# Reordered per-item work in the attention pipeline: query/key normalisation and residual moved earlier on VectorE, query/key transposes moved ahead of the score matmuls on TensorE

A Trainium2 kernel in raw Bass, reviewed for correctness before it was run.

## The reference

~~~python
import numpy as np
import jax
import jax.numpy as jnp
def _softmax(x, axis=-1):
    return jax.nn.softmax(x, axis=axis)
def _gelu(x):
    return jax.nn.gelu(x, approximate=True)
def _silu(x):
    return jax.nn.silu(x)
def _sigmoid(x):
    return jax.nn.sigmoid(x)
def _layernorm(x, axis=-1, eps=1e-05):
    m = jnp.mean(x, axis=axis, keepdims=True)
    v = jnp.var(x, axis=axis, keepdims=True)
    return (x - m) / jnp.sqrt(v + eps)
def _scatter_add(tgt, idx, src, axis=0):
    return tgt.at[idx].add(src)
def _segment_sum(src, seg, n):
    return jax.ops.segment_sum(src, seg, n)
kernel_name = 'mk_cond_resid_d2_seqx_r8_08b205'
def setup_inputs(seed: int=0):
    np.random.seed(seed)
    _w = jnp.asarray
    def _rec_inputs():
        import jax
        import jax.numpy as jnp
        _rk = jax.random.key(seed)
        x = -0.0003929 + 0.9999 * jax.random.normal(jax.random.fold_in(_rk, 1), (128, 32, 256), jnp.float32)
        _lenS = 32 - jax.random.randint(jax.random.fold_in(_rk, 7), (128,), 0, max(1, 32 // 4) + 1, jnp.int32)
        _lenS2 = 32 - jax.random.randint(jax.random.fold_in(_rk, 8), (128,), 0, max(1, 32 // 4) + 1, jnp.int32)
        cond_2048 = 0.00782532 + 1.00527 * jax.random.normal(jax.random.fold_in(_rk, 11), (128, 256), jnp.float32)
        return (x, cond_2048)
    x, cond_2048 = _rec_inputs()
    def _L0_cond_setup():
        import jax, jax.numpy as jnp
        import numpy as np
        HEADS = 16
        EPS = 1e-06
        def _rms_norm(x, g):
            xf = x.astype(jnp.float32)
            y = xf * jax.lax.rsqrt(jnp.mean(xf * xf, axis=-1, keepdims=True) + EPS)
            return y.astype(x.dtype) * g
        key = jax.random.key(seed)
        ks = jax.random.split(key, 6)
        b, n, dim, emb_dim = (4, 256, 256, 256)
        d_head = dim // HEADS
        return {'x': jax.random.normal(ks[0], (b, n, dim), jnp.float32), 'emb': jax.random.normal(ks[1], (b, 1, emb_dim), jnp.float32), 'W_emb': jax.random.normal(ks[2], (emb_dim, 2 * dim), jnp.float32) * emb_dim ** (-0.5), 'b_emb': jnp.zeros((2 * dim,), jnp.float32), 'g_norm': jnp.ones((dim,), jnp.float32), 'W_qkv': jax.random.normal(ks[3], (dim, 3 * dim), jnp.float32) * dim ** (-0.5), 'g_q': jnp.ones((d_head,), jnp.float32), 'g_k': jnp.ones((d_head,), jnp.float32), 'W_out': jax.random.normal(ks[4], (dim, dim), jnp.float32) * dim ** (-0.5)}
    _L0_cond_all = _L0_cond_setup()
    _L0_cond_in = {k: v for k, v in _L0_cond_all.items() if k in ('W_emb', 'b_emb', 'g_norm', 'W_qkv', 'g_q', 'g_k', 'W_out')}
    del _L0_cond_all
    def _L1_cond_setup():
        import jax, jax.numpy as jnp
        import numpy as np
        B, T, D = (16, 128, 256)
        key = jax.random.key(seed)
        k0, k1, k2, k3 = jax.random.split(key, 4)
        scale = 1.0 / np.sqrt(D)
        return {'initial_state': jax.random.normal(k0, (B, D), jnp.float32), 'inputs': jax.random.normal(k1, (B, T, D), jnp.float32), 'W_ih': jax.random.normal(k2, (D, 3 * D), jnp.float32) * scale, 'W_hh': jax.random.normal(k3, (D, 3 * D), jnp.float32) * scale, 'b_ih': jnp.zeros((3 * D,), jnp.float32), 'b_hh': jnp.zeros((3 * D,), jnp.float32)}
    _L1_cond_all = _L1_cond_setup()
    _L1_cond_in = {k: v for k, v in _L1_cond_all.items() if k in ('W_ih', 'W_hh', 'b_ih', 'b_hh')}
    del _L1_cond_all
    return {'x': x, 'cond_2048': cond_2048, 'L0_cond_W_emb': _L0_cond_in['W_emb'], 'L0_cond_b_emb': _L0_cond_in['b_emb'], 'L0_cond_g_norm': _L0_cond_in['g_norm'], 'L0_cond_W_qkv': _L0_cond_in['W_qkv'], 'L0_cond_g_q': _L0_cond_in['g_q'], 'L0_cond_g_k': _L0_cond_in['g_k'], 'L0_cond_W_out': _L0_cond_in['W_out'], 'L1_cond_W_ih': _L1_cond_in['W_ih'], 'L1_cond_W_hh': _L1_cond_in['W_hh'], 'L1_cond_b_ih': _L1_cond_in['b_ih'], 'L1_cond_b_hh': _L1_cond_in['b_hh']}
def reference(x, cond_2048, L0_cond_W_emb, L0_cond_b_emb, L0_cond_g_norm, L0_cond_W_qkv, L0_cond_g_q, L0_cond_g_k, L0_cond_W_out, L1_cond_W_ih, L1_cond_W_hh, L1_cond_b_ih, L1_cond_b_hh):
    import jax
    import jax.numpy as jnp
    def _L0_cond_ref(x, emb, W_emb, b_emb, g_norm, W_qkv, g_q, g_k, W_out):
        import jax, jax.numpy as jnp
        import numpy as np
        HEADS = 16
        EPS = 1e-06
        def _rms_norm(x, g):
            xf = x.astype(jnp.float32)
            y = xf * jax.lax.rsqrt(jnp.mean(xf * xf, axis=-1, keepdims=True) + EPS)
            return y.astype(x.dtype) * g
        b, n, dim = x.shape
        h = HEADS
        d = dim // h
        scale_shift = emb @ W_emb + b_emb
        scale, shift = jnp.split(scale_shift, 2, axis=-1)
        xn = _rms_norm(x, g_norm) * (1.0 + scale) + shift
        qkv = xn @ W_qkv
        qkv = qkv.reshape(b, n, 3, h, d)
        q, k, v = jnp.moveaxis(qkv, 2, 0)
        q = jnp.swapaxes(q, 1, 2)
        k = jnp.swapaxes(k, 1, 2)
        v = jnp.swapaxes(v, 1, 2)
        q = _rms_norm(q, g_q)
        k = _rms_norm(k, g_k)
        logits = jnp.einsum('bhqd,bhkd->bhqk', q, k) * d ** (-0.5)
        attn = jax.nn.softmax(logits, axis=-1)
        o = jnp.einsum('bhqk,bhkd->bhqd', attn, v)
        o = jnp.swapaxes(o, 1, 2).reshape(b, n, dim)
        return o + o @ W_out
    def _L1_cond_ref(initial_state, inputs, W_ih, W_hh, b_ih, b_hh):
        import jax, jax.numpy as jnp
        import numpy as np
        B, T, D = (16, 128, 256)
        def cell(h, x):
            gi = x @ W_ih + b_ih
            gh = h @ W_hh + b_hh
            i_r, i_z, i_n = jnp.split(gi, 3, axis=-1)
            h_r, h_z, h_n = jnp.split(gh, 3, axis=-1)
            r = jax.nn.sigmoid(i_r + h_r)
            z = jax.nn.sigmoid(i_z + h_z)
            n = jnp.tanh(i_n + r * h_n)
            h_new = (1.0 - z) * n + z * h
            return (h_new, h_new)
        xs = jnp.swapaxes(inputs, 0, 1)
        _, hs = jax.lax.scan(cell, initial_state, xs)
        return jnp.swapaxes(hs, 0, 1)
    x = x + _L0_cond_ref(x, cond_2048[:, None, :], L0_cond_W_emb, L0_cond_b_emb, L0_cond_g_norm, L0_cond_W_qkv, L0_cond_g_q, L0_cond_g_k, L0_cond_W_out)
    x = x + _L1_cond_ref(cond_2048, x, L1_cond_W_ih, L1_cond_W_hh, L1_cond_b_ih, L1_cond_b_hh)
    return x
_drawn_inputs = setup_inputs
def setup_inputs(seed=0):
    import zlib
    import numpy as np
    out = dict(_drawn_inputs(seed))
    spreads = {'L0_cond_b_emb': (0.0, 0.1),
     'L0_cond_g_norm': (1.0, 0.2),
     'L0_cond_g_q': (1.0, 0.2),
     'L0_cond_g_k': (1.0, 0.2),
     'L1_cond_b_ih': (0.0, 0.318),
     'L1_cond_b_hh': (0.0, 0.46)}
    factors = {}
    for name, (base, spread) in spreads.items():
        noise = np.random.default_rng([zlib.crc32(name.encode()), seed]).standard_normal(out[name].shape)
        drawn = base * np.exp(spread * noise) if base else spread * noise
        out[name] = jnp.asarray(drawn.astype(out[name].dtype))
    for name, factor in factors.items():
        out[name] = (out[name] * factor).astype(out[name].dtype)
    return out
~~~

## The kernel before

This version passed the check below.

Parts that the change does not touch are left out, as marked.

~~~python
from contextlib import ExitStack
import concourse.bass as bass
from concourse import mybir
F32 = mybir.dt.float32
F32R = mybir.dt.float32r
ALU = mybir.AluOpType
ACT = mybir.ActivationFunctionType
AX_X = mybir.AxisListType.X
P = 128
B, T, D = 128, 32, 256
HEADS, DH = 16, 16
KC = D // P
GB = P // T
NG = B // GB
HC = HEADS // KC
PB = 32
NB = P // PB
BANK = 512
VW = DH + 1
RMS_EPS = 1e-6
LAG_X = 0
LAG_HAT = 1
LAG_MOD = 2
LAG_QK = 3
LAG_V = LAG_QKT = 4
LAG_KEYS = 5
LAG_S = 6
LAG_PV = 7
LAG_OUT = 8
LAG_X2T = 9
UNROLL = 4
FIRST_NORMED = 4
FIRST_LOOPED = 12
def adaptive_attention_gru(
    nc: bass.Bass, x, cond, w_emb, b_emb, g_norm, w_qkv, g_q, g_k, w_out, w_ih, w_hh, b_ih, b_hh, out,
):
    ctx = ExitStack()
    with ctx:
        def sb(name, shape, dt=F32):
            return ctx.enter_context(nc.sbuf_tensor(name, shape, dt))
        def bank(name):
            return ctx.enter_context(nc.psum_tensor(name, [P, BANK], F32))
        def sem(name):
            return ctx.enter_context(nc.semaphore(name))
# ... lines 45 to 79 left out
        NS = 2 * HEADS + 1
# ... lines 81 to 92 left out
        KD, KM = 2 * 2 * 2 * D, 2 * 2 * D
# ... lines 94 to 124 left out
        p_s = ctx.enter_context(nc.psum_tensor("bank3", [P, 2 * BANK], F32))
# ... lines 126 to 219 left out
        def later(g, n):
            return not isinstance(g, int) or g >= n
        def spread(g, slot):
            return (g - slot) * (8 * NB) + 16 * NB
        def pipeline(eng, body, last):
            for i in range(FIRST_LOOPED):
                body(i - i % UNROLL, i % UNROLL)
# ... lines 227 to 229 left out
            for i in range(NG, last + 1):
                body(i - i % UNROLL, i % UNROLL)
        def draining(base, u):
            return isinstance(base, int) and base + u >= NG + LAG_QKT
        def filling(base, u):
# ... lines 235 to 259 left out
        R_COL, Z_COL, IN_COL, HN_COL, SPARE_COL = 0, 2 * B, 0, 2 * B, 3 * B
        block = ctx.enter_context(nc.Block())
        @block.sync
        def _(sp):
# ... lines 264 to 272 left out
            for row, gain in ((18, g_q), (19, g_k)):
                sp.dma_start(vec_rows[row:row + 1, :].rearrange("o (h d) -> o h d", d=DH),
                             gain.unsqueeze(0).unsqueeze(0).broadcast_to([1, HC, DH])).then_inc(vec_loaded, 16)
            load_x(1)
            sp.dma_start(stage_wo[:, :, :], w_out.rearrange("(c p) n -> p c n", p=P)).then_inc(wo_loaded, 16)
# ... lines 278 to 285 left out
            def body(base, u):
                g = group(base, u, LAG_KEYS)
                if g is not None:
                    slot = (u - LAG_KEYS) % 2
                    sp.wait_ge(k_masked_ready, g + 1)
                    for n in range(NB):
                        rows = slice(PB * n, PB * n + PB)
                        sp.dma_start(k_diag[rows, slot, n % 2, :, :, :].rearrange("p r j k -> p (r j k)"),
                                     k_masked[rows, slot, :, :].rearrange("p r f -> p (r f)"))\
                          .then_inc(k_diag_ready[slot], 16)
                v = group(base, u, LAG_V)
                if v is not None:
# ... lines 298 to 316 left out
        def _(pool):
            pool.memset(ident[:, :], 0.0).then_inc(ident_zero, 1)
            pool.wait_ge(ident_zero, 1)
            pool.affine_select(out=ident[:, :], in_=ident[:, :], compare_op=ALU.not_equal, fill=1.0, base=0,
                               pattern=[[-1, P]], channel_multiplier=1).then_inc(ident_ready, 1)
            def body(base, u):
                k = group(base, u, LAG_KEYS)
                if k is not None:
                    slot = (u - LAG_KEYS) % 2
                    pool.wait_ge(qkT_ready, k + 1)
                    if later(k, 2):
                        pool.wait_ge(k_diag_ready[slot], spread(k - 2, slot))
                    if isinstance(k, int) and k == 0:
                        pool.wait_ge(vec_ready, 3)
                    pool.tensor_tensor(k_masked[:, slot, :, :],
                                       qkT[:, slot, D:2 * D].unsqueeze(1).broadcast_to([P, 2, D]),
                                       gqk_parity[:, :].unsqueeze(2).broadcast_to([P, 2, D]),
                                       ALU.mult).then_inc(k_masked_ready, 1)
                g = group(base, u, LAG_MOD)
                if g is not None:
# ... lines 337 to 364 left out
                if n is not None:
# ... lines 366 to 368 left out
                    pool.wait_ge(rs0_ready, n + 1)
                    pool.tensor_tensor(a, y0, y0, ALU.mult).then_inc(newton_step, 1)
                    pool.wait_ge(newton_step, 3 * n + 1)
                    pool.tensor_tensor(b, a, ms4[:, nslot, lo:hi], ALU.mult).then_inc(newton_step, 1)
                    pool.wait_ge(newton_step, 3 * n + 2)
                    pool.tensor_tensor(a, threes[:, lo:hi], b, ALU.subtract).then_inc(newton_step, 1)
                    pool.wait_ge(newton_step, 3 * n + 3)
                    pool.tensor_tensor(rs[:, nslot, lo:hi], a, y0, ALU.mult).then_inc(rs_ready, 1)
            pool.memset(threes[:, :], 3.0).then_inc(threes_ready, 1)
            pool.memset(v_rows[:, :, :, DH:VW], 1.0).then_inc(ones_ready, 1)
            pool.memset(v_diag[:, :, :, :, :], 0.0).then_inc(ones_ready, 1)
            pool.wait_ge(threes_ready, 1)
            pool.wait_ge(ones_ready, 2)
            first = [norm_first[:, i, :] for i in range(7)]
            pool.wait_ge(rs0_ready, LAG_QK)
            pool.tensor_tensor(first[4], first[3], first[3], ALU.mult).then_inc(newton_step, LAG_QK)
            pool.wait_ge(newton_step, LAG_QK)
            pool.tensor_tensor(first[5], first[4], first[1], ALU.mult).then_inc(newton_step, LAG_QK)
            pool.wait_ge(newton_step, 2 * LAG_QK)
            pool.tensor_tensor(first[4], threes[:, 0:FIRST_NORMED], first[5], ALU.subtract).then_inc(newton_step, LAG_QK)
            pool.wait_ge(newton_step, 3 * LAG_QK)
            pool.tensor_tensor(first[6], first[4], first[3], ALU.mult).then_inc(rs_ready, LAG_QK)
            pipeline(pool, body, NG - 1 + LAG_OUT)
            pool.wait_ge(x2T_ready, NG)
# ... lines 393 to 398 left out
            def step(base, s):
                t = base + s
                for c in range(KC):
                    pool.wait_ge(z_ready[c], t + 1)
                    pool.tensor_tensor(zh[:, c, :], z_g[:, c, :], h[:, (s + 1) % 2, c, :],
                                       ALU.mult).then_inc(zh_ready[c], 1)
                pool.wait_ge(h_ready[0], t + 1)
                pool.wait_ge(h_ready[1], t + 1)
# ... lines 407 to 415 left out
        def _(act):
# ... lines 417 to 422 left out
            for n in range(FIRST_NORMED):
                if n >= 1:
                    act.wait_ge(ssx_ready, n)
                act.activation(square_x[:, :], x_in[:, n, :], ACT.Square, scale=(DH / D) ** 0.5,
                               accum_out=norm_first[:, 0, n:n + 1]).then_inc(ssx_ready, 1)
            act.wait_ge(ms4_ready, LAG_QK)
            act.activation(norm_first[:, 2, :], norm_first[:, 1, :], ACT.Ln).then_inc(ln_ready, LAG_QK)
            act.wait_ge(ln_ready, LAG_QK)
            act.activation(norm_first[:, 3, :], norm_first[:, 2, :], ACT.Exp, scale=-0.5).then_inc(rs0_ready, LAG_QK)
            def vectors_and_projection_weights():
                act.wait_ge(vec_ps, 1)
# ... lines 434 to 446 left out
            def body(base, u):
# ... lines 448 to 462 left out
                if g is not None:
                    slot = (u - LAG_PV) % 2
                    act.wait_ge(logits_ready, g + 1)
                    act.activation(logits[:, slot, :], logits[:, slot, :], ACT.Exp).then_inc(probs_ready, 1)
                if draining(base, u) and draining(base, u - 1):
# ... lines 468 to 478 left out
                if g is not None:
                    act.wait_ge(qk_ps, g + 1)
                    act.activation(square_qk[:, :], p_qk[(u - LAG_QK) % 2][:, :], ACT.Square).then_inc(sq_ready, 1)
                g = group(base, u, LAG_OUT)
                if g is not None:
# ... lines 484 to 491 left out
                if v is not None:
# ... lines 493 to 495 left out
                    if later(v, 2):
                        act.wait_ge(v_diag_ready[(u - LAG_V) % 2], spread(v - 2, (u - LAG_V) % 2))
                d = group(base, u, LAG_X2T)
                if d is not None and not draining(base, u):
                    act.wait_ge(x2T_ps, d + 1)
                if v is not None:
                    act.copy(v_rows[:, (u - LAG_V) % 2, :, 0:DH],
                             p_v.rearrange("p (h d) -> p h d", h=HEADS)).then_inc(v_ready, 1)
                if not draining(base, u):
                    result(d)
                x_hat = group(base, u, LAG_HAT)
                if x_hat is not None:
                    first = isinstance(x_hat, int) and x_hat < FIRST_NORMED
                    act.wait_ge(rs_ready, LAG_QK if first else x_hat + 1)
                    if later(x_hat, 2):
                        act.wait_ge(xT_ps, x_hat - 1)
                if not filling(base, u):
                    input_high_part(m, (u - LAG_MOD) % 2)
                if x_hat is not None:
                    slot = (u - LAG_HAT) % 2
                    act.activation(xhat[:, slot, :], x_in[:, x_hat, :], ACT.Copy,
                                   scale=norm_first[:, 6, x_hat:x_hat + 1] if first else rs[:, slot, NS - 1:NS])\
                       .then_inc(xhat_ready, 1)
                n = norm_item(base, u)
                if n is not None:
# ... lines 521 to 524 left out
                    act.activation(rs0[:, nslot, lo:hi], ln_ms[:, nslot, lo:hi], ACT.Exp,
                                   scale=-0.5).then_inc(rs0_ready, 1)
                g = group(base, u, LAG_QKT)
                if g is not None:
                    slot = (u - LAG_QKT) % 2
                    act.wait_ge(qkT_ps, g + 1)
                    if later(g, 2):
                        act.wait_ge(k_masked_ready, g - 1)
                    act.copy(qkT[:, slot, :], p_qkT[:, :]).then_inc(qkT_ready, 1)
                if isinstance(base, int) and base + u == 0:
                    vectors_and_projection_weights()
# ... lines 536 to 563 left out
        def _(dve):
            dve.memset(operands[:, 0:KD], 0.0).then_inc(k_diag_clear, 1)
            dve.wait_ge(ident_ready, 1)
            dve.tensor_reduce(head_rows[:, :], ident[:, :].rearrange("p (h d) -> p h d", d=DH),
                              AX_X, ALU.add).then_inc(parity_step, 1)
            dve.wait_ge(parity_step, 1)
            dve.tensor_reduce(parity[:, :], head_rows[:, :].rearrange("p (n r) -> p r n", r=2),
                              AX_X, ALU.add).then_inc(parity_step, 1)
            dve.wait_ge(ssx_ready, FIRST_NORMED)
            dve.tensor_scalar(norm_first[:, 1, :], norm_first[:, 0, :], 4.0 / DH, 4.0 * RMS_EPS,
                              ALU.mult, ALU.add).then_inc(ms4_ready, LAG_QK)
            def modulation():
                dve.wait_ge(vec_cols_ready, 1)
                dve.scalar_tensor_tensor(out=gqk[:, :], in0=gq_col, scalar=DH ** -0.5, in1=gk_col,
                                         op0=ALU.mult, op1=ALU.mult).then_inc(vec_ready, 1)
                dve.wait_ge(parity_step, 2)
                dve.wait_ge(vec_ready, 1)
                dve.tensor_scalar(gqk_parity[:, :], parity[:, :], gqk[:, 0:1], None, ALU.mult).then_inc(vec_ready, 1)
                dve.tensor_scalar(bemb1[:, :], bemb[:, 0:KC], 1.0, None, ALU.add).then_inc(vec_ready, 1)
                dve.wait_ge(emb_ps, 1)
                dve.wait_ge(vec_ready, 3)
                for c in range(KC):
                    dve.tensor_scalar(mod_scale[:, c, :, :].rearrange("p g b -> p (g b)"), p_s[:, c * B:c * B + B],
                                      bemb1[:, c:c + 1], gnorm[:, c:c + 1], ALU.add, ALU.mult)
                for c in range(KC):
                    last = dve.tensor_scalar(mod_shift[:, c, :, :].rearrange("p g b -> p (g b)"),
                                             p_s[:, (KC + c) * B:(KC + c) * B + B], bemb[:, KC + c:KC + c + 1], None,
                                             ALU.add)
                last.then_inc(mod_ready, 1)
            def projection_weights():
                dve.wait_ge(wqkv_hi_ready, 1)
                dve.tensor_tensor(wqkv_lo[:, :, :], stage_w[:, :, :], wqkv_hi[:, :, :].bitcast(F32),
                                  ALU.subtract).then_inc(wqkv_ready, 1)
            def output_weights():
                dve.wait_ge(wo_loaded, 16)
                dve.wait_ge(ident_ready, 1)
                for c in range(KC):
                    last = dve.tensor_tensor(stage_wo[:, c, c * P:c * P + P], stage_wo[:, c, c * P:c * P + P],
                                             ident[:, :], ALU.add)
                last.then_inc(wo_sum, 1)
                dve.wait_ge(wo_sum, 1)
                dve.tensor_copy(wo_hi[:, :, :], stage_wo[:, :, :]).then_inc(wo_hi_ready, 1)
                dve.wait_ge(wo_hi_ready, 1)
                dve.tensor_tensor(wo_lo[:, :, :], stage_wo[:, :, :], wo_hi[:, :, :].bitcast(F32),
                                  ALU.subtract).then_inc(wo_ready, 1)
            def gru_biases():
                dve.tensor_tensor(bsum[:, :], bih[:, 0:2 * KC], bhh[:, 0:2 * KC], ALU.add).then_inc(gru_bias, 1)
                dve.wait_ge(gru_bias, 1)
                dve.tensor_scalar(bneg[:, :], bsum[:, :], -1.0, None, ALU.mult).then_inc(gru_bias_ready, 1)
            def residual(o, slot):
                if o is not None:
                    dve.wait_ge(w_ps, o + 1)
                    if later(o, 2):
                        dve.wait_ge(x2T_ps, o - 1)
                    dve.tensor_tensor(x2[:, slot, :], p_w, x_in[:, o, :], ALU.add).then_inc(x2_ready, 1)
            def body(base, u):
                o = group(base, u, LAG_OUT)
                if o is not None:
                    slot = (u - LAG_OUT) % 2
                    o_heads = p_o[:, 0:GB * HEADS // 4 * VW].rearrange("p (n f) -> p n f", f=VW)
                    dve.wait_ge(o_ps, o + 1)
                    dve.reciprocal(inv_sum[:, slot, :], o_heads[:, :, DH]).then_inc(inv_ready, 1)
                if not draining(base, u):
                    residual(group(base, u, LAG_OUT + 1), (u - LAG_OUT - 1) % 2)
                if o is not None:
                    dve.wait_ge(inv_ready, o + 1)
                    dve.tensor_tensor(o_sb[:, slot, :].rearrange("p (n d) -> p n d", d=DH), o_heads[:, :, 0:DH],
                                      inv_sum[:, slot, :].unsqueeze(2).broadcast_to([P, HEADS, DH]),
                                      ALU.mult).then_inc(o_ready, 1)
                g = group(base, u, LAG_PV)
                if g is not None:
                    slot = (u - LAG_PV) % 2
                    dve.wait_ge(probs_ready, g + 1)
                    if later(g, 2):
                        dve.wait_ge(o_ps, g - 1)
                    dve.transpose(probsT[:, slot, :, :].rearrange("p h q -> p (h q)"), logits[:, slot, :])\
                       .then_inc(probsT_ready, 1)
                if o is not None:
                    slot = (u - LAG_OUT) % 2
                    dve.wait_ge(o_ready, o + 1)
                    if later(o, 2):
                        dve.wait_ge(oT_lo_ready, o - 1)
                    dve.transpose(oT[:, slot, :], o_sb[:, slot, :]).then_inc(oT_ready, 1)
                if draining(base, u):
                    residual(group(base, u, LAG_OUT + 1), (u - LAG_OUT - 1) % 2)
                if draining(base, u) and base + u - NG - LAG_QKT < KC:
                    c = base + u - NG - LAG_QKT
                    dve.wait_ge(wih_hi_ready, 1)
                    dve.tensor_tensor(wih_lo[:, c, :], stage_w[:, c, :], wih_hi[:, c, :].bitcast(F32),
                                      ALU.subtract).then_inc(wih_ready, 1)
                g = group(base, u, LAG_MOD)
                if g is not None:
                    slot = (u - LAG_MOD) % 2
                    dve.wait_ge(xT_ps, g + 1)
                    if isinstance(g, int) and g == 0:
                        dve.wait_ge(mod_ready, 1)
                    if later(g, 2):
                        dve.wait_ge(xn_ready, g - 1)
                    dve.tensor_tensor(xmod[:, slot, :].rearrange("p (c b t) -> p c b t", c=KC, b=GB),
                                      p_xT.rearrange("p (c b t) -> p c b t", c=KC, b=GB),
                                      mod_scale[:, :, g, :].unsqueeze(3).broadcast_to([P, KC, GB, T]),
                                      ALU.mult).then_inc(xmod_ready, 1)
                g = group(base, u, LAG_QKT)
                if g is not None:
                    slot = (u - LAG_QKT) % 2
                    dve.wait_ge(rs_ready, g + LAG_QK + 1)
                    if later(g, 2):
                        dve.wait_ge(qkT_ps, g - 1)
                    dve.tensor_tensor(qkn[:, slot, :].rearrange("p (h d) -> p h d", d=DH),
                                      p_qk[slot][:, :].rearrange("p (h d) -> p h d", d=DH),
                                      rs[:, (u - 1) % 2, 0:2 * HEADS].unsqueeze(2).broadcast_to([P, 2 * HEADS, DH]),
                                      ALU.mult).then_inc(qkn_ready, 1)
                g = group(base, u, LAG_QK)
                nslot = u % 2
                if g is not None:
                    dve.wait_ge(sq_ready, g + 1)
                    dve.tensor_reduce(ss[:, nslot, 0:2 * HEADS],
                                      square_qk[:, :].rearrange("p (h d) -> p h d", d=DH),
                                      AX_X, ALU.add).then_inc(ssqk_ready, 1)
                n = norm_item(base, u)
                if n is not None:
                    lo, hi = norm_columns(n)
                    dve.wait_ge(ssqk_ready, g + 1)
                    if hi == NS:
                        dve.wait_ge(ssx_ready, n + 1)
                    dve.tensor_scalar(ms4[:, nslot, lo:hi], ss[:, nslot, lo:hi], 4.0 / DH, 4.0 * RMS_EPS,
                                      ALU.mult, ALU.add).then_inc(ms4_ready, 1)
                g = group(base, u, LAG_S)
                if g is not None:
                    slot = (u - LAG_S) % 2
                    dve.wait_ge(s_ps, g + 1)
                    dve.tensor_reduce(row_max[:, slot, :].rearrange("p (i h) -> p i h", i=2), s_heads, AX_X,
                                      ALU.max).then_inc(max_ready, 1)
                if g is not None:
                    slot = (u - LAG_S) % 2
                    dve.wait_ge(max_ready, g + 1)
                    if later(g, 2):
                        dve.wait_ge(probsT_ready, g - 1)
                    dve.tensor_tensor(logits[:, slot, :].rearrange("p (i h k) -> p i h k", i=2, k=T), s_heads,
                                      row_max[:, slot, :].rearrange("p (i h) -> p i h", i=2).unsqueeze(3)
                                      .broadcast_to([P, 2, HEADS // 2, T]),
                                      ALU.subtract).then_inc(logits_ready, 1)
                if isinstance(base, int) and base + u == LAG_X:
                    modulation()
                if isinstance(base, int) and base + u == LAG_MOD:
                    projection_weights()
                if isinstance(base, int) and base + u == LAG_V:
                    gru_biases()
                    output_weights()
            pipeline(dve, body, NG + LAG_OUT)
            dve.wait_ge(pair_hi_ready, 1)
            dve.tensor_tensor(pair_lo[:, 0, :, :], x2T_pair(0), pair_hi[:, 0, :, :].bitcast(F32),
                              ALU.subtract).then_inc(pair_lo_ready, 1)
            def store_step(t, s, pair_slot):
                dve.wait_ge(y_ps, t + 1)
                if s % 2 == 0 and later(t, 4):
                    dve.wait_ge(out_done[s // 2], (t - s) * 4)
                for c in range(KC):
                    last = dve.tensor_copy(y_out[:, s // 2, s % 2, c * P:c * P + P],
                                           gru_bank(pair_slot, c, 1)[:, SPARE_COL:SPARE_COL + P])
                last.then_inc(y_ready, 1)
            def step(base, s):
                t = base + s
                pair_slot, e = s // 2, s % 2
                for c in range(KC):
                    xnh = gru_bank(pair_slot, c, 1)
                    dve.wait_ge(r_ready[c], t + 1)
                    dve.scalar_tensor_tensor(out=rh[:, c, :], in0=xnh[:, HN_COL:HN_COL + B],
                                             scalar=bhh[:, 2 * KC + c:2 * KC + c + 1], in1=r_g[:, c, :],
                                             op0=ALU.add, op1=ALU.mult).then_inc(rh_ready[c], 1)
                    dve.wait_ge(rh_ready[c], t + 1)
                    dve.tensor_tensor(npre[:, c, :], xnh[:, IN_COL + e * B:IN_COL + e * B + B], rh[:, c, :],
# ... lines 736 to 738 left out
                    dve.wait_ge(n_ready[c], t + 1)
                    dve.tensor_tensor(zn[:, c, :], omz[:, c, :], n_g[:, c, :], ALU.mult).then_inc(zn_ready[c], 1)
                    dve.wait_ge(zn_ready[c], t + 1)
                    dve.wait_ge(zh_ready[c], t + 1)
# ... lines 743 to 748 left out
        def _(pe):
            def products(dst, hi, lo, whi, wlo, start=True):
                terms = [(a[c], w[c]) for c in range(KC) for a, w in ((hi, whi), (hi, wlo), (lo, whi))]
                for i, (a, w) in enumerate(terms):
                    last = pe.matmul(dst, a, w, start=start and i == 0, stop=i == len(terms) - 1,
                                     skip_group_check=True)
                return last
            pe.wait_ge(ident_ready, 1)
            pe.wait_ge(cond_loaded, 16)
            for c in range(KC):
                last = pe.transpose(p_w[:, c * B:c * B + B], cond_sb[:, c * P:c * P + P], ident[:, :])
            last.then_inc(condT_ps, 1)
            pe.wait_ge(condT_ready, 1)
            pe.wait_ge(emb_loaded, 16)
            for m in range(2 * KC):
                for c in range(KC):
                    last = pe.matmul(p_s[:, m * B:m * B + B], w_emb_sb[:, c, m * P:m * P + P], h[:, 1, c, :],
                                     start=c == 0, stop=c == KC - 1)
            last.then_inc(emb_ps, 1)
            pe.wait_ge(vec_loaded, 16 * 6)
            pe.transpose(p_o[:, 0:20], vec_rows[:, :], ident[0:20, 0:20]).then_inc(vec_ps, 1)
            def projection_input(u, lag):
                slot = (u - lag) % 2
# ... lines 772 to 783 left out
            def state_gates(s, c, k, opens=False):
# ... lines 785 to 787 left out
                for name, dst in (("z", rz[:, Z_COL + e * B:Z_COL + e * B + B]), ("n", xnh[:, HN_COL:HN_COL + B]),
                                  ("r", rz[:, R_COL + e * B:R_COL + e * B + B])):
                    last = pe.matmul(dst, gate(w_hh_sb, name, c)[k], moving,
                                     start=k == 0 and (name == "n" or opens and name == "z"), stop=k == KC - 1,
                                     skip_group_check=True)
                return last
            def first_input_gates(c):
                gates = [(name, gru_bank(0, c, part)[:, col:col + 2 * B])
# ... lines 796 to 803 left out
                for name, dst in gates:
                    for k in range(KC):
                        last = pe.matmul(dst, gate(wih_hi, name, c)[k], pair_lo[:, 0, k, :], start=False,
                                         stop=k == KC - 1, skip_group_check=True)
                return last
            def query_key_products(base, u):
                g = group(base, u, LAG_QK)
                if g is not None:
                    pe.wait_ge(xn_lo_ready, g + 1)
                    if isinstance(g, int) and g == 0:
                        pe.wait_ge(wqkv_ready, 1)
                    if later(g, 2):
                        pe.wait_ge(qkn_ready, g - 1)
                    hi, lo = projection_input(u, LAG_QK)
                    products(p_qk[(u - LAG_QK) % 2][:, :], hi, lo, [wqkv_hi[:, c, 0:2 * D] for c in range(KC)],
                             [wqkv_lo[:, c, 0:2 * D] for c in range(KC)]).then_inc(qk_ps, 1)
            def input_transposes(base, u):
                g = group(base, u, LAG_MOD)
                if g is not None:
# ... lines 823 to 828 left out
                    for c in range(KC):
                        last = pe.transpose(p_xT[:, c * P:c * P + P], xhat[:, (u - LAG_MOD) % 2, c * P:c * P + P],
                                            ident[:, :])
                    last.then_inc(xT_ps, 1)
            FIRST_GATES = (((0, 0),), ((0, 1),), (), ((1, 0),), ((1, 1),))
            def result_transposes(base, u):
                d = group(base, u, LAG_X2T)
                if d is not None:
# ... lines 837 to 839 left out
                    for c in range(KC):
                        last = pe.transpose(p_x2T[:, c * P:c * P + P], x2[:, (u - LAG_X2T) % 2, c * P:c * P + P],
                                            ident[:, :])
                    last.then_inc(x2T_ps, 1)
            def output_projection(base, u):
                g = group(base, u, LAG_OUT)
                if g is not None:
                    slot = (u - LAG_OUT) % 2
                    pe.wait_ge(oT_lo_ready, g + 1)
                    m = group(base, u, LAG_MOD)
# ... lines 850 to 857 left out
                             [wo_hi[:, c, :] for c in range(KC)], [wo_lo[:, c, :] for c in range(KC)])\
                        .then_inc(w_ps, 1)
            def value_products(base, u):
                g = group(base, u, LAG_PV)
                if g is not None:
                    pe.wait_ge(probsT_ready, g + 1)
                    pe.wait_ge(v_diag_ready[(u - LAG_PV) % 2], spread(g, (u - LAG_PV) % 2))
                    if later(g, 1):
                        pe.wait_ge(o_ready, g)
                    for hq in range(HEADS // 4):
                        for j in range(4):
                            c, e = hq // 2, hq % 2
                            head = HC * c + 2 * j + e
                            column = HC * (j // 2) + NB * c + 2 * e + j % 2
                            dst = p_o[32 * j:32 * j + 32, 0:GB * HEADS // 4 * VW]\
                                .rearrange("p (b n f) -> p b n f", b=GB, f=VW)[:, :, hq, :]
                            last = pe.matmul(dst, probsT[:, (u - LAG_PV) % 2, column, :],
                                             v_diag[:, (u - LAG_PV) % 4, :, head, :], start=True, stop=True)
                    last.then_inc(o_ps, 1)
            def body(base, u):
                if filling(base, u):
                    input_transposes(base, u)
                    query_key_products(base, u)
                else:
                    query_key_products(base, u)
                    input_transposes(base, u)
                g = group(base, u, LAG_V)
                if not isinstance(base, int):
                    pe.wait_ge(v_ready, g)
                elif base + u > LAG_V:
                    pe.wait_ge(v_ready, min(base + u - LAG_V, NG))
                if not draining(base, u):
                    result_transposes(base, u)
                if g is not None:
                    hi, lo = projection_input(u, LAG_V)
                    products(p_v, hi, lo, [wqkv_hi[:, c, 2 * D:3 * D] for c in range(KC)],
                             [wqkv_lo[:, c, 2 * D:3 * D] for c in range(KC)]).then_inc(v_ps, 1)
                if draining(base, u) and FIRST_GATES[base + u - NG - LAG_QKT]:
                    pe.wait_ge(hh_loaded, 16)
                    pe.wait_ge(qkT_ready, NG)
                    pe.wait_ge(qkn_ready, NG)
                    if base + u >= NG + LAG_S:
                        pe.wait_ge(logits_ready, NG)
                    for c, k in FIRST_GATES[base + u - NG - LAG_QKT]:
                        state_gates(0, c, k, opens=True)
                g = group(base, u, LAG_S)
                if g is not None:
                    slot = (u - LAG_S) % 2
                    pe.wait_ge(ident_ready, 1)
                    pe.wait_ge(k_diag_ready[slot], spread(g, slot))
                    if later(g, 1):
                        pe.wait_ge(logits_ready, g)
                    for c in range(KC):
                        for b in range(GB):
                            for i in range(2):
                                rows = slice(2 * PB * i, 2 * PB * i + 2 * PB)
                                last = pe.matmul(s_tiles[i][T * b:T * b + T, c * P:c * P + P]
                                                 .rearrange("p (r n k) -> p n r k", r=2, k=T),
                                                 qkT[rows, slot, c * P + T * b:c * P + T * b + T],
                                                 k_diag[rows, slot, :, :, GB * c + b, :], start=True, stop=True)
                    last.then_inc(s_ps, 1)
                g = group(base, u, LAG_QKT)
                if g is not None:
                    slot = (u - LAG_QKT) % 2
                    pe.wait_ge(qkn_ready, g + 1)
                    if later(g, 1):
                        pe.wait_ge(qkT_ready, g)
                    for m in range(2 * KC):
                        last = pe.transpose(p_qkT[:, m * P:m * P + P], qkn[:, slot, m * P:m * P + P], ident[:, :])
                    last.then_inc(qkT_ps, 1)
                value_products(base, u)
                if draining(base, u):
                    result_transposes(base, u)
                output_projection(base, u)
            pipeline(pe, body, NG - 1 + LAG_X2T)
            def output_transposes(t, s, slot):
                pe.wait_ge(yT_ready, t + 1)
                if later(t, 1):
                    pe.wait_ge(y_ready, t)
                for c in range(KC):
                    last = pe.transpose(gru_bank(slot, c, 1)[:, SPARE_COL:SPARE_COL + P], yT[:, s % 2, c, :],
                                        ident[:, :])
                last.then_inc(y_ps, 1)
            pe.wait_ge(x2T_ready, NG)
            pe.wait_ge(wih_ready, KC)
            for c in range(KC):
                first_input_gates(c).then_inc(gates_ps[c], 1)
            def step(base, s):
                t = base + s
                slot, e = s // 2, s % 2
                if later(t, 1):
                    pe.wait_ge(h_ready[0], t)
                    state_gates(s, 0, 0)
                    pe.wait_ge(h_ready[1], t)
                    state_gates(s, 0, 1).then_inc(gates_ps[0], 1)
                    output_transposes(t - 1, (s - 1) % 4, 1 - slot)
                    state_gates(s, 1, 0)
                    state_gates(s, 1, 1).then_inc(gates_ps[1], 1)
                if has_pair(base, s // 2 + 1):
                    pe.wait_ge(pair_lo_ready, pair_index(base, s // 2 + 1) + 1)
                    input_gates(1 - slot, e, 0)
                    if later(t, 1):
                        pe.wait_ge(y_ready, t)
                    input_gates(1 - slot, e, 1)
            gru_steps(pe, step)
            output_transposes(T - 1, 3, 0)
_INS = ['x', 'cond_2048', 'L0_cond_W_emb', 'L0_cond_b_emb', 'L0_cond_g_norm', 'L0_cond_W_qkv', 'L0_cond_g_q',
        'L0_cond_g_k', 'L0_cond_W_out', 'L1_cond_W_ih', 'L1_cond_W_hh', 'L1_cond_b_ih', 'L1_cond_b_hh']
_OUTS = [((B, T, D), 'float32')]
def kernel(**inputs):
    import numpy as _np
    import concourse.bacc as _bacc
    from concourse import mybir as _mybir
    from concourse.bass_utils import run_bass_kernel_spmd as _run
    nc = _bacc.Bacc("TRN2", target_bir_lowering=False, num_devices=1)
    arrays, args = {}, []
    for name in _INS:
        a = _np.ascontiguousarray(inputs[name])
        arrays[f"in_{name}_dram"] = a
        args.append(nc.dram_tensor(f"in_{name}_dram", a.shape, _mybir.dt.from_np(a.dtype), kind="ExternalInput").ap())
    for i, (shape, dtype) in enumerate(_OUTS):
        dt = _mybir.dt.from_np(_np.dtype(dtype))
        args.append(nc.dram_tensor(f"out_{i}_dram", shape, dt, kind="ExternalOutput").ap())
# ... lines 981 to 984 left out
~~~

## The change

The change shortens the chain from the normalised queries and keys to their transposed copy. VectorE now performs the residual and the `qkn` scaling at the top of each pipeline trip, and TensorE issues the four `p_qkT` transposes before the score matmuls of an older item. ScalarE can then evacuate `p_qkT` while TensorE works on the scores. The waits for the scores are kept in front of the transposes, and the redundant `ident_ready` wait is dropped.

~~~diff
--- before.py
+++ after.py
@@ -616,16 +616,26 @@
                     if later(o, 2):
                         dve.wait_ge(x2T_ps, o - 1)
                     dve.tensor_tensor(x2[:, slot, :], p_w, x_in[:, o, :], ALU.add).then_inc(x2_ready, 1)
             def body(base, u):
+                if not draining(base, u):
+                    residual(group(base, u, LAG_OUT + 1), (u - LAG_OUT - 1) % 2)
+                g = group(base, u, LAG_QKT)
+                if g is not None:
+                    slot = (u - LAG_QKT) % 2
+                    dve.wait_ge(rs_ready, g + LAG_QK + 1)
+                    if later(g, 2):
+                        dve.wait_ge(qkT_ps, g - 1)
+                    dve.tensor_tensor(qkn[:, slot, :].rearrange("p (h d) -> p h d", d=DH),
+                                      p_qk[slot][:, :].rearrange("p (h d) -> p h d", d=DH),
+                                      rs[:, (u - 1) % 2, 0:2 * HEADS].unsqueeze(2).broadcast_to([P, 2 * HEADS, DH]),
+                                      ALU.mult).then_inc(qkn_ready, 1)
                 o = group(base, u, LAG_OUT)
                 if o is not None:
                     slot = (u - LAG_OUT) % 2
                     o_heads = p_o[:, 0:GB * HEADS // 4 * VW].rearrange("p (n f) -> p n f", f=VW)
                     dve.wait_ge(o_ps, o + 1)
                     dve.reciprocal(inv_sum[:, slot, :], o_heads[:, :, DH]).then_inc(inv_ready, 1)
-                if not draining(base, u):
-                    residual(group(base, u, LAG_OUT + 1), (u - LAG_OUT - 1) % 2)
                 if o is not None:
                     dve.wait_ge(inv_ready, o + 1)
                     dve.tensor_tensor(o_sb[:, slot, :].rearrange("p (n d) -> p n d", d=DH), o_heads[:, :, 0:DH],
                                       inv_sum[:, slot, :].unsqueeze(2).broadcast_to([P, HEADS, DH]),
@@ -662,18 +672,8 @@
                     dve.tensor_tensor(xmod[:, slot, :].rearrange("p (c b t) -> p c b t", c=KC, b=GB),
                                       p_xT.rearrange("p (c b t) -> p c b t", c=KC, b=GB),
                                       mod_scale[:, :, g, :].unsqueeze(3).broadcast_to([P, KC, GB, T]),
                                       ALU.mult).then_inc(xmod_ready, 1)
-                g = group(base, u, LAG_QKT)
-                if g is not None:
-                    slot = (u - LAG_QKT) % 2
-                    dve.wait_ge(rs_ready, g + LAG_QK + 1)
-                    if later(g, 2):
-                        dve.wait_ge(qkT_ps, g - 1)
-                    dve.tensor_tensor(qkn[:, slot, :].rearrange("p (h d) -> p h d", d=DH),
-                                      p_qk[slot][:, :].rearrange("p (h d) -> p h d", d=DH),
-                                      rs[:, (u - 1) % 2, 0:2 * HEADS].unsqueeze(2).broadcast_to([P, 2 * HEADS, DH]),
-                                      ALU.mult).then_inc(qkn_ready, 1)
                 g = group(base, u, LAG_QK)
                 nslot = u % 2
                 if g is not None:
                     dve.wait_ge(sq_ready, g + 1)
@@ -899,15 +899,25 @@
                     if base + u >= NG + LAG_S:
                         pe.wait_ge(logits_ready, NG)
                     for c, k in FIRST_GATES[base + u - NG - LAG_QKT]:
                         state_gates(0, c, k, opens=True)
-                g = group(base, u, LAG_S)
-                if g is not None:
+                scores = group(base, u, LAG_S)
+                if scores is not None:
                     slot = (u - LAG_S) % 2
-                    pe.wait_ge(ident_ready, 1)
-                    pe.wait_ge(k_diag_ready[slot], spread(g, slot))
+                    pe.wait_ge(k_diag_ready[slot], spread(scores, slot))
+                    if later(scores, 1):
+                        pe.wait_ge(logits_ready, scores)
+                g = group(base, u, LAG_QKT)
+                if g is not None:
+                    slot = (u - LAG_QKT) % 2
+                    pe.wait_ge(qkn_ready, g + 1)
                     if later(g, 1):
-                        pe.wait_ge(logits_ready, g)
+                        pe.wait_ge(qkT_ready, g)
+                    for m in range(2 * KC):
+                        last = pe.transpose(p_qkT[:, m * P:m * P + P], qkn[:, slot, m * P:m * P + P], ident[:, :])
+                    last.then_inc(qkT_ps, 1)
+                if scores is not None:
+                    slot = (u - LAG_S) % 2
                     for c in range(KC):
                         for b in range(GB):
                             for i in range(2):
                                 rows = slice(2 * PB * i, 2 * PB * i + 2 * PB)
@@ -915,17 +925,8 @@
                                                  .rearrange("p (r n k) -> p n r k", r=2, k=T),
                                                  qkT[rows, slot, c * P + T * b:c * P + T * b + T],
                                                  k_diag[rows, slot, :, :, GB * c + b, :], start=True, stop=True)
                     last.then_inc(s_ps, 1)
-                g = group(base, u, LAG_QKT)
-                if g is not None:
-                    slot = (u - LAG_QKT) % 2
-                    pe.wait_ge(qkn_ready, g + 1)
-                    if later(g, 1):
-                        pe.wait_ge(qkT_ready, g)
-                    for m in range(2 * KC):
-                        last = pe.transpose(p_qkT[:, m * P:m * P + P], qkn[:, slot, m * P:m * P + P], ident[:, :])
-                    last.then_inc(qkT_ps, 1)
                 value_products(base, u)
                 if draining(base, u):
                     result_transposes(base, u)
                 output_projection(base, u)
~~~

## The check

The check is the build for the chip, then a run in the instruction-level simulator with its race detector on. The run must end, and the outputs must be finite and agree with the reference within bounds. The ways it can end:

A. it passes
B. a data race: two accesses to the same memory (SBUF, PSUM or DRAM) that nothing orders, a PSUM bank conflict among them
C. a semaphore race: a wait that different increments can meet, or an increment or clear that is not ordered with a wait and can change what the wait sees
D. deadlock or hang: instructions wait on each other for ever, whether the build finds the cycle, the simulator stops, or the run times out
E. NaN or inf turns up in an output or on the way
F. wrong values: finite, but they differ from the reference by more than the check allows
G. a read of memory that was never written or still holds another tile's data, or an access out of bounds
H. the build refuses the kernel: no space, an operand or instruction that the hardware rules do not allow, or a check of the builder such as low-precision accumulation
I. the chip stops the program with an error

## The review, before the run

**`qkT`, two slots (least trusted).** ScalarE writes it with `act.copy(qkT[:, slot, :], p_qkT[:, :])`, where slot is `(u - LAG_QKT) % 2`, that is `(u - 4) % 2`. GpSimd reads it for `k_masked`, and the score matmuls read `qkT[rows, slot, ...]` with slot `(u - LAG_S) % 2`, that is `(u - 6) % 2`. In one trip `u`, the copy of item `u-4` and the scores of item `u-6` therefore use the same slot.

The copy is guarded by two waits. `act.wait_ge(k_masked_ready, g - 1)` covers GpSimd's read of item `g-2`. `act.wait_ge(qkT_ps, g + 1)` covers the transposes. No visible ScalarE wait names `s_ps`.

In the old order, the scores of item `g-2` were issued on TensorE before the transposes of item `g`. TensorE completes matmuls in program order, so `qkT_ps >= g+1` also meant that the score reads had finished. In the new order, `last.then_inc(qkT_ps, 1)` stands before the score loop, so it says nothing about those reads.

Numbers at `u = 6`:
- Scores are item 0, slot 0. Transposes are item 2, which also uses slot 0.
- TensorE waits for `k_diag_ready[0] >= 64`, issues four transposes and raises `qkT_ps` to 3.
- It then starts 2 × 4 × 2 = 16 score matmuls that read `qkT[:, 0]`.
- ScalarE waits for `qkT_ps >= 3` and `k_masked_ready >= 1`. The second was already true before `k_diag` could be loaded.
- ScalarE may therefore overwrite `qkT[:, 0]` while the score matmuls still read it.

Other ScalarE waits in the same trip do not close this. `logits_ready` for the `LAG_PV` item reaches only `u-6`, which covers the scores of item `u-7`. The `x2T_ps` wait and the V work refer to TensorE work issued before this trip's scores. The norm step depends on `ms4`, which VectorE produces before it waits for `s_ps`. Only a wait in the omitted ScalarE lines that covers those reads, such as one on `s_ps`, could save it, and the old order made such a wait unnecessary.

**Hoisted score waits.** `k_diag_ready` and `logits_ready` now precede the transposes. They order the scores after their producers and after the previous readers of `p_s`. They do not order ScalarE's later write after the score reads.

**`p_qkT`.** The transposes still wait for `qkT_ready >= g`, so the previous evacuation is complete. Safe.

**`qkn` and `p_qk`.** VectorE still waits for `rs_ready >= u`, which the norm step of trip `u-1` supplies, and for `qkT_ps >= g-1`. `query_key_products` still waits for `qkn_ready >= g-1` before it reuses a `p_qk` bank. Safe.

**Weaker meaning of `qkn_ready`.** It no longer implies the same trip's `xmod`, `probsT` or `oT`. Visible consumers of those results have their own semaphores. The omitted waits in `input_transposes` deserve a small doubt about `p_xT`.

**Residual.** `w_ps >= o+1` comes from the previous trip's output projection, and `x2T_ps >= o-1` from two trips back. Moving it ahead of the reciprocal changes no operand. The draining branch keeps its place.

**Deadlock.** VectorE's early `qkn` needs only work of earlier trips, the previous trip's norm work among it. TensorE's transposes need this trip's `qkn`. The score waits need the keys from trip `u-1` and the logits from the end of VectorE trip `u-1`. No cycle appears.

**Semaphore counts.** Each moved block keeps one increment per item. `k_diag_ready` gains 4 × 16 = 64 per item, matching `spread`. TensorE already waited for `ident_ready` at its start, so dropping the inner wait is safe.

**Shapes, dtypes, numerics.** These are unchanged. If the overlapped write lands early, some scores would use queries two items newer, but the unordered pair itself is the first thing the race detector should meet.

Chances: A 5%, B 88%, C 1%, D 2%, E 0.5%, F 2.5%, G 0.5%, H 0.4%, I 0.1%.

Forecast: B

## The result

The version failed with a data race.

~~~text
RaceCondition: Single-core race (core 0)
WRITE(qkT) without proper synchronization with prior op READ(qkT) which is PE instruction #76, but this WRITE is only synchronized with PE instructions through #75.
Prior Instruction I-2609 :  PE Matmult out=[dt.float32@bank3_set:[[1024, 32], [32, 2], [64, 2], [1, 32]]] in=[dt.float32@operands_set:[[3584, 64], [256, 4], [1, 32]], dt.float32@qkT_set:[[1024, 64], [1, 32]]] start_tensor_calc=True stop_tensor_calc=True tile_size=(64, 32) tile_position=(0, 0) 
Current Instruction I-985 : ACT TensorCopy wait:S[k_masked_ready]>=1 out=[dt.float32@qkT_set:[[1024, 128], [1, 512]]] in=[dt.float32@bank2_set:[[512, 128], [1, 512]]]  update:S[qkT_ready]++1
~~~

## The repair

A later version passed the same check. Against the failing version:

~~~diff
--- before.py
+++ after.py
@@ -524,18 +524,19 @@
                     act.wait_ge(ln_ready, n + 1)
                     act.activation(rs0[:, nslot, lo:hi], ln_ms[:, nslot, lo:hi], ACT.Exp,
                                    scale=-0.5).then_inc(rs0_ready, 1)
                 g = group(base, u, LAG_QKT)
                 if g is not None:
                     slot = (u - LAG_QKT) % 2
                     act.wait_ge(qkT_ps, g + 1)
                     if later(g, 2):
                         act.wait_ge(k_masked_ready, g - 1)
+                        act.wait_ge(s_ps, g - 1)
                     act.copy(qkT[:, slot, :], p_qkT[:, :]).then_inc(qkT_ready, 1)
                 if isinstance(base, int) and base + u == 0:
                     vectors_and_projection_weights()
             pipeline(act, body, NG + LAG_X2T)
             act.wait_ge(x2T_ready, NG)
             def split_pair(u, slot):
                 act.copy(pair_hi[:, slot, :, :], x2T_pair(u)).then_inc(pair_hi_ready, 1)
             split_pair(0, 0)
             act.preload_act_table(ACT.Sigmoid)
~~~

## Why

**The fault.** The TensorE half of the change separated two things that had shared one semaphore. `qkT` has two slots, chosen by item parity. In trip `u`, ScalarE copies item `u-4` into `qkT[:, slot, :]`, while the score matmuls of item `u-6` read `qkT[rows, slot, ...]`. These two items always use the same slot.

The copy's two guards are `act.wait_ge(qkT_ps, g + 1)` and `act.wait_ge(k_masked_ready, g - 1)`. The second covers GpSimd's read only. Before the change, the scores of item `g-2` stood ahead of the transposes of item `g` in TensorE's program. The increment of `qkT_ps` on the last transpose therefore also told ScalarE that those reads were over. The change put the transposes and `last.then_inc(qkT_ps, 1)` ahead of the score loop, and no other wait took over that meaning.

**The message, counted out.** The write carries `wait:S[k_masked_ready]>=1`, so `g - 1 = 1`. That gives `g = 2`, slot 0, trip 6.

The printed TensorE matmuls and transposes up to that point are:
- Prologue: 2 transposes of `cond_sb`, 8 products into `p_s`, 1 transpose of `vec_rows`, in all 11.
- Input transposes, trips 2 to 6: 5 × 2 = 10.
- Query/key products, trips 3 to 6: 4 × 6 = 24.
- Value products with `wqkv`, trips 4 to 6: 3 × 6 = 18.
- `p_qkT` transposes, trips 4 to 6: 3 × 4 = 12.

The sum is 75. Instruction #75 is the last transpose of item 2, and it carries the third increment of `qkT_ps`. Instruction #76 is the first score matmul of item 0. Its printed 64 rows and `tile_position=(0, 0)` agree with `c = b = i = 0`. The tool says that the copy is synchronised through #75 and collides with #76, which is this boundary.

**A second edge lost.** The DMA that writes `k_diag[rows, slot, ...]` for item `g` waits for `k_masked_ready`. The GpSimd work behind that waits for `qkT_ready, k + 1`, which follows the ScalarE copy and so `qkT_ps`. In the old order this chain also kept the DMA behind the score matmuls of item `g-2`, which read the same `k_diag` slot. In the failing version the printed lines no longer order that pair. The run stopped at `qkT`, so a `k_diag` race is not run, and some SP and GpSimd lines are left out.

**The repair.** The added line is `act.wait_ge(s_ps, g - 1)`, in front of the copy and under `later(g, 2)`. `s_ps` is raised by the last score matmul of each item, so `g - 1` increments mean that items 0 to `g-2` have been read. At `g = 2` the wait is for 1. Items 0 and 1 have no earlier item in their slot.

This is a cure, because the write now waits for the read itself. Since `qkT_ready` comes after the copy, the same line also restores the `k_diag` chain. It adds no cycle: the scores of trip `u` need keys and logits of earlier trips, not this trip's copy, and the repaired version passed.

The reordering of VectorE and the dropped `ident_ready` wait have nothing to do with the fault, and the repair leaves both alone. The repair also means that the copy of item `g` no longer overlaps the scores of item `g-2`. The runs shown say nothing of speed, nor of what values the failing version would have given.

## On a chip

Yes, it could do harm: ScalarE may overwrite query columns in SBUF before the remaining score matmuls have loaded them, which would give finite but wrong scores without an error. This rests on the code and on the Trainium skill, "Trainium Architecture — The Big Picture", which says that the engines run in parallel, ordered only by semaphores, and that unsynchronised access to shared memory is a real hazard. Whether the copy overtakes the reads in practice is not run.

## The review in hindsight

The review was right. The step that decided it was asking what `qkT_ps >= g+1` had implied under the old order and then finding that "it says nothing about those reads" once the increment stood before the score loop. Its numbers for `u = 6` (scores of item 0, transposes of item 2, slot 0, `k_masked_ready >= 1`) agree with the tool's message, which prints the last of them; the items and the slot follow from it and from the instruction count.

There is one real gap. The review applied that reasoning to `qkT` only. For `k_diag` it wrote that the hoisted waits "order the scores after their producers" and checked the count of 64 per item, but did not ask who writes the slot next. `sp.wait_ge(k_masked_ready, g + 1)` and `pool.wait_ge(qkT_ready, k + 1)` lead back to `qkT_ps`, so the same move weakened the guard on the `k_diag` rewrite. That did not alter the forecast.

## What to carry to other kernels

When an instruction that raises a semaphore moves ahead of other work on its engine, list every instruction it used to follow, because waiters may have relied on the increment as proof that those had finished too. Follow the waiters through the chain: the signal here ordered the rewrite of `qkT` directly and, by the printed lines, that of `k_diag` through two more semaphores. For a double-buffered tile, name the last reader of the slot on each engine and look for a wait that covers each such reader, on its own semaphore or on one that implies it, before the next write.
